# A change to a kernel

A Trainium2 kernel in raw Bass. Each change is traced through the code before it is run; then its result is given, and at the end why.

## The inputs

From the reference program:

~~~python
kernel_name = 'mk_macaron_d1_jaxref_r8_bf0d4b'
_drawn_inputs = setup_inputs
def setup_inputs(seed: int=0):
    np.random.seed(seed)
    _w = jnp.asarray
    def _L0_attn_setup():
        import jax, jax.numpy as jnp
        import numpy as np
        DIM = 128
        HEADS = 16
        HEAD_DIM = 64
        WINDOW = 64
        key = jax.random.key(seed)
        ks = jax.random.split(key, 9)
        s = lambda fan_in: 1.0 / np.sqrt(fan_in)
        x = jax.random.normal(ks[0], (2, 256, DIM), dtype=jnp.float32)
        W1 = jax.random.uniform(ks[1], (DIM, DIM), jnp.float32, -s(DIM), s(DIM))
        b1 = jax.random.uniform(ks[2], (DIM,), jnp.float32, -s(DIM), s(DIM))
        W2 = jax.random.uniform(ks[3], (DIM, DIM), jnp.float32, -s(DIM), s(DIM))
        b2 = jax.random.uniform(ks[4], (DIM,), jnp.float32, -s(DIM), s(DIM))
        Wg = jax.random.uniform(ks[5], (3 * HEADS * HEAD_DIM, DIM), jnp.float32, -s(DIM), s(DIM))
        bg = jax.random.uniform(ks[6], (3 * HEADS * HEAD_DIM,), jnp.float32, -s(DIM), s(DIM))
        Wo = jax.random.uniform(ks[7], (DIM, HEADS * HEAD_DIM), jnp.float32, -s(HEADS * HEAD_DIM), s(HEADS * HEAD_DIM))
        bo = jax.random.uniform(ks[8], (DIM,), jnp.float32, -s(HEADS * HEAD_DIM), s(HEADS * HEAD_DIM))
        return {'x': x, 'W1': W1, 'b1': b1, 'W2': W2, 'b2': b2, 'Wg': Wg, 'bg': bg, 'Wo': Wo, 'bo': bo}
    _L0_attn_in = _L0_attn_setup()
    def _L0_ffn_setup():
        import jax, jax.numpy as jnp
        import numpy as np
        DIM = 128
        HIDDEN = 384
        SCALE = 1.0 / 127.0
        def _dequant(w_int, dtype):
            return w_int.astype(dtype) * jnp.asarray(SCALE, dtype)
        key = jax.random.key(seed)
        k_x, k_g, k_u, k_d = jax.random.split(key, 4)
        x = jax.random.normal(k_x, (4, 256, DIM), dtype=jnp.float32)
        w_gate = jax.random.randint(k_g, (HIDDEN, DIM), -127, 128, dtype=jnp.int32)
        w_up = jax.random.randint(k_u, (HIDDEN, DIM), -127, 128, dtype=jnp.int32)
        w_down = jax.random.randint(k_d, (DIM, HIDDEN), -127, 128, dtype=jnp.int32)
        return {'x': x, 'w_gate': w_gate, 'w_up': w_up, 'w_down': w_down}
    _L0_ffn_in = _L0_ffn_setup()
    _d = {'L0_attn_x': _L0_attn_in['x'], 'L0_attn_W1': _L0_attn_in['W1'], 'L0_attn_b1': _L0_attn_in['b1'], 'L0_attn_W2': _L0_attn_in['W2'], 'L0_attn_b2': _L0_attn_in['b2'], 'L0_attn_Wg': _L0_attn_in['Wg'], 'L0_attn_bg': _L0_attn_in['bg'], 'L0_attn_Wo': _L0_attn_in['Wo'], 'L0_attn_bo': _L0_attn_in['bo'], 'L0_ffn_w_gate': _L0_ffn_in['w_gate'], 'L0_ffn_w_up': _L0_ffn_in['w_up'], 'L0_ffn_w_down': _L0_ffn_in['w_down']}
    _x0 = _d['L0_attn_x']
    _d['L0_attn_x'] = jax.random.normal(jax.random.fold_in(jax.random.key(seed), 1), (4, 1024, 128), dtype=_x0.dtype)
    del _x0
    return _d
def setup_inputs(seed=0):
    import zlib
    import numpy as np
    out = dict(_drawn_inputs(seed))
    spreads = {}
    factors = {'L0_attn_W1': 8.0,
     'L0_attn_b1': 8.0,
     'L0_attn_W2': 8.0,
     'L0_attn_b2': 8.0,
     'L0_attn_Wg': 8.0,
     'L0_attn_bg': 8.0,
     'L0_attn_Wo': 8.0,
     'L0_attn_bo': 8.0}
    for name, (base, spread) in spreads.items():
        noise = np.random.default_rng([zlib.crc32(name.encode()), seed]).standard_normal(out[name].shape)
        drawn = base * np.exp(spread * noise) if base else spread * noise
        out[name] = jnp.asarray(drawn.astype(out[name].dtype))
    for name, factor in factors.items():
        out[name] = (out[name] * factor).astype(out[name].dtype)
    return out
~~~

## The kernel

This version passes the check below. Parts that the changes do not touch are left out, as marked.

~~~python
from contextlib import ExitStack
import concourse.bass as bass
from concourse import mybir
F32 = mybir.dt.float32
F32R = mybir.dt.float32r
BF16 = mybir.dt.bfloat16
I32 = mybir.dt.int32
ALU = mybir.AluOpType
ACT = mybir.ActivationFunctionType
AX = mybir.AxisListType
P = 128
BANK = 512
MASKED = -3.0e38
EPS = 1e-5
class Tally:
    def __init__(self, sem, events, step=1):
        self.sem, self.events, self.step = sem, list(events), step
        self.per_pass = len(self.events) * step
    def after(self, event, turn):
        return (turn + 1) * self.per_pass + (self.events.index(event) + 1) * self.step
    def before(self, event, turn):
        return turn * self.per_pass + (self.events.index(event) + 1) * self.step
def macaron(nc, x, w1t, b1, w2t, b2, wqkvt, bqk, bv, wot, bo, wgatet, wupt, wdownt, out):
    TOK, D = x.shape
    BATCH, N = 4, TOK // 4
    DH, WINDOW = 64, 64
    PAIRS = wot.shape[0] // P
    TURNS = BATCH * PAIRS
    HID = wgatet.shape[1]
    HB = HID // P
    FS = 1.0 / 127.0
    CH = 512
    CHUNKS = TOK // CH
    CT = CH // P
    assert D == P and N == 1024 and CH == BANK
    STEPS = N // P
# ... lines 37 to 42 left out
    T_LAG, PV_LAG = 3, 5
    HEADS = "AB"
    SCORE = (0, 2)
    TRANSPOSED = (4, 5)
    ATTEND = 6
    MISC = 7
    ATTEND_AT = {5: 0, 7: 1, 1: 2, 3: 3}
    OUTPUTS = {6: "o0", 0: "o1", 2: "o2", 4: "o3"}
    JOBS = {1: "v0", 2: "k0", 3: "v1", 4: "k1", 5: "q0", 6: "q1"}
    FIRST = {"k0": 4, "k1": 5, "q0": 6, "q1": 3}
    JOB_ORDER = list(JOBS.values())
    T_BANK = {"ln1": 1, "ln2": 7}
    DOWN = 0
    WORK = 7
    hidden_keys = [(q * P + WINDOW, w) for q, w in zip(at_step, width)]
    EARLY = [lo >= BANK for lo, _ in hidden_keys]
    with ExitStack() as ctx:
        def sb(name, shape, dt=F32):
            return ctx.enter_context(nc.sbuf_tensor(name, shape, dt))
        def sem(name):
            return ctx.enter_context(nc.semaphore(name))
# ... lines 64 to 69 left out
        bqk_sb = sb("bqk_sb", [P, PAIRS, 2])
        bv_sb = sb("bv_sb", [P, PAIRS])
# ... lines 72 to 77 left out
        xres = sb("xres", [P, TOK // P * D])
# ... lines 79 to 87 left out
        wq_sb = probs[3][:].rearrange("p h n -> p (h n)")[:, 0:PAIRS * P]
# ... lines 89 to 96 left out
        LNS = ["ln1", "ln2"]
        xn = {"ln1": [sb(f"xn_ln1{k}", [P, CT, D]) for k in range(2)], "ln2": [sb("xn_ln2", [P, CT, D])]}
        stats = {ln: [sb(f"stats_{ln}{k}", [P, CT, 6]) for k in range(2)] for ln in LNS}
        mv = {ln: [sb(f"mv_{ln}{k}", [P, CT, 2]) for k in range(3)] for ln in LNS}
        rstd = {ln: [sb(f"rstd_{ln}{k}", [P, CT]) for k in range(3)] for ln in LNS}
# ... lines 102 to 105 left out
        wk_raw = vs[1][:].rearrange("p k d -> p (k d)")
        w_parts = (kt[1], kt[0])
        h_parts = qt[1]
        h_dram = nc.dram_tensor("h_split", [P, 2, TOK], F32, kind="Internal").ap()
        w_dram = nc.dram_tensor("w_split", [P, 2, 2, PAIRS * P], F32, kind="Internal").ap()
# ... lines 111 to 115 left out
        bvx = vs[0]
        banks = ctx.enter_context(nc.psum_tensor("banks", [P, 8, BANK], F32))
        ints_loaded = sem("ints_loaded")
        x_loaded = [sem(f"x_loaded{k}") for k in range(3)]
        loaded = sem("loaded")
# ... lines 121 to 124 left out
        bq_scaled = sem("bq_scaled")
        bvx_ready = sem("bvx_ready")
# ... lines 127 to 130 left out
        w_high = sem("w_high")
        w_low = sem("w_low")
        w_stored = sem("w_stored")
# ... lines 134 to 137 left out
        def phase(name, lns):
            t = Phase()
            T = lambda n, ev, step=1: Tally(sem(f"{name}_{n}"), ev, step)
# ... lines 141 to 159 left out
        pa, pd = phase("a", LNS), phase("d", LNS[:1])
        T = lambda n, ev, step=1: Tally(sem(n), ev, step)
# ... lines 162 to 170 left out
        def taker(c, g):
            return int(g == 2) if c % 2 else g % 2
# ... lines 173 to 198 left out
        def done(eng, tally, event, t):
            if t >= 0:
                eng.wait_ge(tally.sem, tally.after(event, t))
        def chunk(t):
            return slice(t * CH, (t + 1) * CH)
        def give_credits(eng, name):
            for t in credits[name]:
                eng.sem_inc(t.sem, t.per_pass)
        def half(h):
            return slice(DH * h, DH * h + DH)
        def back(i, c, lag):
            return (i, c - lag) if c >= lag else (i - 1, c - lag + STEPS)
        def two_back(i, c):
            p = c // 2
            return (p - 2, i) if p >= 2 else (p + 2, i - 1)
        def last_pair(i, p):
            return (p - 1, i) if p else (STEPS // 2 - 1, i - 1)
        def job_turn(job, i):
            return i + 1 if job[0] in "kq" else i - 1 if job in ("o1", "o2", "o3") else i
        def runs(job, carry, more):
            return more if job[0] in "kq" else carry or job not in ("o1", "o2", "o3")
        block = ctx.enter_context(nc.Block())
        @block.sync
        def _(sp):
# ... lines 223 to 227 left out
            for dst, src in ((iload[:, 0:HID], wgatet), (iload[:, HID:2 * HID], wupt),
                             (iload[:, 2 * HID:3 * HID].rearrange("p (j n) -> p j n", j=HB), wdownt.rearrange("(j p) n -> p j n", p=P))):
                sp.dma_start(dst, src).then_inc(ints_loaded, 16)
            for k in (1, 2):
                sp.dma_start(resident[:, x_parts[k], :], x_src[:, x_parts[k], :]).then_inc(x_loaded[k], 16)
            for dst, src in (
                (w1_sb[:], w1t), (w2_sb[:], w2t), (b1_sb[:], b1), (b2_sb[:], b2),
                (bqk_sb[:], bqk.rearrange("p (g t) -> p g t", t=2)), (bv_sb[:], bv),
                (wo_sb[:], wot.rearrange("(g p) n -> p g n", p=P)), (bo_row[:], bo), (wq_sb, wqkvt[:, 0:PAIRS * P]), (wk_raw, wqkvt[:, PAIRS * P:2 * PAIRS * P]),
            ):
                sp.dma_start(dst, src).then_inc(loaded, 16)
            w_src = wqkvt.rearrange("p (t g n) -> p t g n", t=3, n=P)
            def load_slots(n, r):
                h_at = sp.snap((n // PAIRS) * N) if not isinstance(n, int) else 0
                g_at = sp.snap(n % PAIRS) if not isinstance(n, int) else n
                if not isinstance(n, int):
                    sp.wait_ge(proj_v.sem, proj_v.after("v1", n - 2))
                    sp.wait_ge(qk_done.sem, qk_done.after("q1", n - 2))
                if not (isinstance(n, int) and n == 0):
                    sp.wait_ge(slots.sem, slots.after("b", n - 1))
                sp.dma_start(hslot[r][:], h_sb[:, bass.ds(h_at, N)]).then_inc(slots.sem, 16)
                sp.dma_start(wslot[r][:, 2 - 2 * r, :].unsqueeze(1), w_src[:, 2, bass.ds(g_at, 1), :]).then_inc(slots.sem, 16)
                sp.dma_start(bslot[r][:].unsqueeze(1), bqk_sb[:, bass.ds(g_at, 1), :]).then_inc(slots.sem, 16)
            def store_rows(t):
                sp.wait_ge(pa.h_low.sem, pa.h_low.after("h", t))
                for k in range(2):
                    sp.dma_start(h_dram[:, k, chunk(t)], h_parts[k][:, t % 2 * CH:(t % 2 + 1) * CH].bitcast(F32)).then_inc(h_stored[t % 2], 16)
            def load_parts(n):
                h_at = sp.snap((n // PAIRS) * N) if not isinstance(n, int) else 0
                g_at = sp.snap((n % PAIRS) * P) if not isinstance(n, int) else n * P
                if not isinstance(n, int):
                    sp.wait_ge(proj_qk.sem, proj_qk.after("q1", n - 1))
                    sp.wait_ge(parts.sem, parts.after("w", n - 2))
                for k in range(2):
                    sp.dma_start(hsplit[k].bitcast(F32), h_dram[:, k, bass.ds(h_at, N)]).then_inc(parts.sem, 16)
                sp.dma_start(wsplit[:].bitcast(F32), w_dram[:, :, :, bass.ds(g_at, P)]).then_inc(parts.sem, 16)
            sp.wait_ge(bq_scaled, 2)
            for j, src in enumerate((wq_sb, wk_raw)):
                sp.dma_start(wslot[0][:, j, :], src[:, 0:P]).then_inc(first_slot, 16)
            for j in range(2):
                sp.wait_ge(w_low, j + 1)
                for k in range(2):
                    sp.dma_start(w_dram[:, j, k, :], w_parts[j][k][:].bitcast(F32)).then_inc(w_stored, 16)
            store_rows(0)
            store_rows(1)
            sp.wait_ge(pa.h.sem, pa.h.after("h", N // CH - 1))
            load_slots(0, 0)
            load_slots(1, 1)
            for t in range(2, CHUNKS - 2):
                store_rows(t)
            sp.wait_ge(pa.gu.sem, pa.gu.after(f"u{HB - 1}", CHUNKS - 1))
            sp.wait_ge(w_stored, 16 * 4)
            for k in range(2):
                sp.wait_ge(h_stored[k], 16 * (CHUNKS - 2))
            load_parts(1)
            for t in range(CHUNKS - 2, CHUNKS):
                store_rows(t)
            for k in range(2):
                sp.wait_ge(h_stored[k], 16 * CHUNKS)
            def value_halves(n, r):
                sp.wait_ge(v_done.sem, v_done.after("v1", n))
                sp.wait_ge(attended.sem, attended.after(STEPS // 2 - 1, n - 1))
                for h in range(2):
                    sp.dma_start(vh[half(h), :, half(h)], vs[r][0:DH, 1:STEPS, half(h)]).then_inc(halves.sem, 16)
            sp.wait_ge(zeroed, 1)
            sp.wait_ge(pa.h.sem, pa.h.after("h", CHUNKS - 1))
# ... lines 294 to 301 left out
            with sp.Fori(0, CHUNKS) as t:
                at = sp.snap(t * CT)
                sp.wait_ge(pd.x1.sem, pd.x1.after("x", t))
                sp.dma_start(out_dst[:, bass.ds(at, CT), :], resident[:, bass.ds(at, CT), :]).then_inc(stored, 16)
            sp.wait_ge(stored, 16 * CHUNKS)
        @block.gpsimd
        def _(pool):
# ... lines 309 to 318 left out
            def rstd_of(ph, ln, t):
                done(pool, ph.stat[ln], f"a{CT - 1}", t)
                done(pool, ph.norm[ln], "n3", t - 3)
                pool.sem_inc(idle, 1)
                nc.gpsimd.tensor_scalar(veps[ln][:], mv[ln][t % 3][:, :, 1], EPS, None, ALU.add).then_inc(ph.rstd[ln].sem, 1)
                done(pool, ph.rstd[ln], "e", t)
                nc.gpsimd.tensor_tensor(rstd[ln][t % 3][:], veps[ln][:], mhalf[:], ALU.pow).then_inc(ph.rstd[ln].sem, 1)
            def layernorm(ph, t):
                done(pool, ph.rstd["ln1"], "r", t)
                done(pool, ph.tr["ln1"], "t", t - 2)
                pool.sem_inc(idle, 1)
                for k in range(CT):
                    nc.gpsimd.tensor_scalar(xn["ln1"][t % 2][:, k, :], xres[:, t * CH + k * D:t * CH + (k + 1) * D], mv["ln1"][t % 3][:, k, 0:1],
                                            rstd["ln1"][t % 3][:, k:k + 1], ALU.subtract, ALU.mult).then_inc(ph.norm["ln1"].sem, 1)
            def add_bias(t):
                if t == 0:
                    pool.wait_ge(bo_done, 2)
                done(pool, pa.norm["ln2"], "n3", t)
                here = xres[:, chunk(t)].rearrange("p (k d) -> p k d", d=D)
                nc.gpsimd.tensor_tensor(here, here, bo_all[:].unsqueeze(1).to_broadcast([P, CT, P]), ALU.add).then_inc(pa.biased.sem, 1)
            def feed_forward(ph):
                for t in range(3):
                    rstd_of(ph, "ln1", t)
                    if t < 2:
                        layernorm(ph, t)
                if ph is pa:
                    nc.gpsimd.memset(vh[:], 0.0).then_inc(zeroed, 1)
                for t in range(CHUNKS + 2):
                    if ph is pa and 0 <= t - 2 < CHUNKS:
                        rstd_of(pa, "ln2", t - 2)
                    if t + 2 < CHUNKS:
                        layernorm(ph, t + 2)
                    if ph is pa and 0 <= t - 2 < CHUNKS:
                        add_bias(t - 2)
                    if t + 3 < CHUNKS:
                        rstd_of(ph, "ln1", t + 3)
            feed_forward(pa)
            def normalise(c, i):
                pool.wait_ge(inverted.sem, inverted.after(c, i))
                pool.sem_inc(idle, 1)
                for h in range(2):
                    here = probs[c][:, h, 0:fulls[c] * P]
                    last = nc.gpsimd.tensor_scalar(here, here, recips[:, c, h:h + 1], None, ALU.mult)
                    if shared[c]:
                        last = nc.gpsimd.tensor_scalar(ends[c][:, half(h)], probs[c][:, h, fulls[c] * P:width[c]], recips[:, c, h:h + 1], None, ALU.mult)
                    last.then_inc(normed.sem, 1)
            with pool.Fori(0, TURNS) as i:
                for c in range(STEPS):
                    normalise(c, i)
            feed_forward(pd)
        @block.scalar
        def _(act):
            give_credits(act, "scalar")
            def queries_keys(name, n, r, bank=MISC):
                kind, j = name[0], int(name[1])
                act.wait_ge(proj_qk.sem, proj_qk.after(name, n))
                nc.scalar.activation((qt if kind == "q" else kt)[r][0][:, j * BANK:(j + 1) * BANK], banks[:, bank, :], ACT.Identity,
                                     bias=bslot[r][:, 0:1] if kind == "q" else bslot[r][:, 1:2]).then_inc(qk_high.sem, 1)
            def copy_transposed(ph, ln, t):
                done(act, ph.tr[ln], "t", t)
                if ln == "ln1":
                    done(act, ph.gu, f"u{HB - 1}", t - 2)
                    nc.scalar.activation(xth[t % 2][:, 0, :], banks[:, T_BANK[ln], :], ACT.Copy).then_inc(ph.copied[ln].sem, 1)
                else:
                    done(act, ph.m1, "m", t - 1)
                    nc.scalar.activation(x2t[:], banks[:, T_BANK[ln], :], ACT.Copy).then_inc(ph.copied[ln].sem, 1)
            def silus(ph, t):
                for j in range(HB):
                    done(act, ph.gu, f"g{j}", t)
                    done(act, ph.hid, f"h{j}", t - 1)
                    nc.scalar.activation(gated[:, j, :], banks[:, 1 + j, :], ACT.Silu, scale=FS).then_inc(ph.silu.sem, 1)
            def inner(t):
                done(act, pa.m1, "m", t)
                done(act, pa.m2, "m", t - 1)
                nc.scalar.activation(y1[:], banks[:, T_BANK["ln2"], :], ACT.Silu, bias=b1_sb[:]).then_inc(pa.y1.sem, 1)
            def hidden_state(t):
                done(act, pa.m2, "m", t)
                nc.scalar.activation(h_sb[:, chunk(t)], banks[:, T_BANK["ln2"], :], ACT.Identity, bias=b2_sb[:]).then_inc(pa.h.sem, 1)
                act.wait_ge(pa.h.sem, pa.h.after("h", t))
                if t >= 2:
                    act.wait_ge(h_stored[t % 2], 16 * 2 * (t // 2))
                nc.scalar.activation(h_parts[0][:, t % 2 * CH:(t % 2 + 1) * CH], h_sb[:, chunk(t)], ACT.Copy).then_inc(pa.h_high.sem, 1)
            def weight_parts():
                act.wait_ge(bq_scaled, 2)
                act.wait_ge(loaded, 16 * 10)
                for j, src in enumerate((wq_sb, wk_raw)):
                    nc.scalar.activation(w_parts[j][0][:], src, ACT.Copy).then_inc(w_high, 1)
            def feed_forward(ph):
                if ph is pa:
                    copy_transposed(ph, "ln1", 0)
                for t in range(CHUNKS + 3):
                    if t < CHUNKS:
                        silus(ph, t)
                    if ph is pa and t == 0:
                        act.wait_ge(bo_done, 1)
                        nc.scalar.activation(bo_all[:], banks[:, WORK, 0:P], ACT.Copy).then_inc(bo_done, 1)
                    if ph is pa and t == 1:
                        weight_parts()
                    if ph is pa and 0 <= t - 3 < CHUNKS:
                        hidden_state(t - 3)
                    if t + 1 < CHUNKS:
                        copy_transposed(ph, "ln1", t + 1)
                    if ph is pa and 0 <= t - 2 < CHUNKS:
                        if t - 2 == CHUNKS - 1:
                            queries_keys("q0", 0, 0, FIRST["q0"])
                        copy_transposed(pa, "ln2", t - 2)
                        if t - 2 == CHUNKS - 2:
                            act.wait_ge(w_stored, 16 * 4)
                            queries_keys("k0", 0, 0, FIRST["k0"])
                        if t - 2 == CHUNKS - 1:
                            queries_keys("q1", 0, 0, FIRST["q1"])
                        inner(t - 2)
                        if t - 2 == CHUNKS - 2:
                            queries_keys("k1", 0, 0, FIRST["k1"])
                        if t - 2 == CHUNKS - 1:
                            act.wait_ge(pa.y1.sem, pa.y1.after("y", t - 2))
                            nc.scalar.activation(spare[:], b1_sb[:], ACT.Exp, scale=0.0).then_inc(table, 1)
            feed_forward(pa)
            def exps(c, i):
                act.wait_ge(turned.sem, turned.after((c, groups[c] - 1), i - 1))
                for h in range(2):
                    act.wait_ge(maxed.sem, maxed.after(f"{c}{HEADS[h]}", i))
                    src = banks[:, SCORE[h]:SCORE[h] + 2, :].rearrange("p b n -> p (b n)")[:, 0:width[c]]
                    nc.scalar.activation(probs[c][:, h, :], src, ACT.Exp, bias=negmax[:, c, h:h + 1],
                                         accum_out=sums[:, c, h:h + 1]).then_inc(exped.sem, 1)
            def take(c, g, i):
                act.wait_ge(turned.sem, turned.after((c, g), i))
                act.wait_ge(attended.sem, attended.after(*two_back(i, c)))
                w = min(4, turns_in[c] - 4 * g)
                nc.scalar.activation(probst[c // 2 % 2][:, 4 * g:4 * g + w, c % 2 * P:(c % 2 + 1) * P],
                                     banks[:, TRANSPOSED[g % 2], 0:w * P].rearrange("p (t q) -> p t q", q=P), ACT.Copy).then_inc(taken[0].sem, 1)
            def attention_out(p, i):
                act.wait_ge(attended.sem, attended.after(p, i))
                act.wait_ge(wo_done.sem, wo_done.after(f"o{p}", i - 1))
                nc.scalar.activation(attn[:, p, :], banks[:, ATTEND, 0:2 * P], ACT.Copy).then_inc(attn_out.sem, 1)
            def step(c, i, r, carry=True, more=True):
                ti, tc = back(i, c, T_LAG)
                turning = carry or c >= T_LAG
                mine = [g for g in range(groups[tc]) if turning and taker(tc, g) == 0]
                for g in mine:
                    if g < 2:
                        take(tc, g, ti)
                exps(c, i)
                if c in ATTEND_AT and (carry or c >= PV_LAG):
                    for g in mine:
                        if g >= 2:
                            take(tc, g, ti)
                    attention_out(ATTEND_AT[c], i if c >= PV_LAG else i - 1)
                job = JOBS.get(c, "none")
                if job[0] in "kq" and runs(job, carry, more):
                    queries_keys(job, job_turn(job, i), 1 - r if job_turn(job, 0) else r)
                if c not in ATTEND_AT or not (carry or c >= PV_LAG):
                    for g in mine:
                        if g >= 2:
                            take(tc, g, ti)
            for c in range(STEPS):
                if c == 1:
                    for k in range(2):
                        act.wait_ge(h_stored[k], 16 * CHUNKS)
                step(c, 0, 0, carry=False)
            with act.Fori(0, TURNS // 2 - 1) as i2:
                for c in range(STEPS):
                    step(c, i2 * 2 + 1, 1)
                for c in range(STEPS):
                    step(c, i2 * 2 + 2, 0)
            for c in range(STEPS):
                step(c, TURNS - 1, 1, more=False)
            for c in range(PV_LAG):
                if c < T_LAG:
# ... lines 488 to 490 left out
                if c == 2:
                    copy_transposed(pd, "ln1", 0)
                if c in ATTEND_AT:
                    attention_out(ATTEND_AT[c], TURNS - 1)
            feed_forward(pd)
        @block.vector
        def _(dve):
            give_credits(dve, "vector")
            nc.vector.memset(ones_row[:], 1.0).then_inc(consts, 1)
            nc.vector.memset(bvx[:], 1.0).then_inc(consts, 1)
            dve.wait_ge(consts, 2)
            def statistics(ph, ln, t):
                done(dve, ph.norm[ln], "n3", t - 3)
                if ln == "ln2":
                    done(dve, ph.x1, "x", t)
                for k in range(CT):
                    nc.vector.bn_stats(stats[ln][t % 2][:, k, :], xres[:, t * CH + k * D:t * CH + (k + 1) * D]).then_inc(ph.stat[ln].sem, 1)
                done(dve, ph.stat[ln], f"s{CT - 1}", t)
                for k in range(CT):
                    nc.vector.bn_aggr(mv[ln][t % 3][:, k, :], stats[ln][t % 2][:, k, :]).then_inc(ph.stat[ln].sem, 1)
            def layernorm2(t):
                done(dve, pa.tr["ln2"], "t", t - 1)
                done(dve, pa.rstd["ln2"], "r", t)
                for k in range(CT):
                    last = nc.vector.tensor_scalar(xn["ln2"][0][:, k, :], xres[:, t * CH + k * D:t * CH + (k + 1) * D], mv["ln2"][t % 3][:, k, 0:1],
                                                   rstd["ln2"][t % 3][:, k:k + 1], ALU.subtract, ALU.mult)
                last.then_inc(pa.norm["ln2"].sem, 1)
            def low(ph, t):
                done(dve, ph.copied["ln1"], "c", t)
                done(dve, ph.gu, f"u{HB - 1}", t - 2)
                nc.vector.tensor_tensor(xth[t % 2][:, 1, :], banks[:, T_BANK["ln1"], :], xth[t % 2][:, 0, :], ALU.subtract).then_inc(ph.xlo.sem, 1)
            def gate(ph, t):
                for j in range(HB):
                    done(dve, ph.silu, f"g{j}", t)
                    done(dve, ph.gu, f"u{j}", t)
                    done(dve, ph.down, "d", t - 2)
                    nc.vector.tensor_tensor(hidden[t % 2][:, j, :], gated[:, j, :], banks[:, 1 + HB + j, :], ALU.mult).then_inc(ph.hid.sem, 1)
            def residual(ph, t):
                done(dve, ph.down, "d", t)
                here = xres[:, chunk(t)]
                nc.vector.scalar_tensor_tensor(out=here, in0=banks[:, DOWN, :], scalar=0.5 * FS * FS, in1=here,
                                               op0=ALU.mult, op1=ALU.add).then_inc(ph.x1.sem, 1)
            def weight_rests():
                for j, src in enumerate((wq_sb, wk_raw)):
                    dve.wait_ge(w_high, j + 1)
                    nc.vector.tensor_tensor(w_parts[j][1][:], src, w_parts[j][0][:], ALU.subtract).then_inc(w_low, 1)
            def row_rests(t):
                done(dve, pa.h_high, "h", t)
                if t >= 2:
                    dve.wait_ge(h_stored[t % 2], 16 * 2 * (t // 2))
                cols = slice(t % 2 * CH, (t % 2 + 1) * CH)
                nc.vector.tensor_tensor(h_parts[1][:, cols], h_sb[:, chunk(t)], h_parts[0][:, cols], ALU.subtract).then_inc(pa.h_low.sem, 1)
            def queries_keys_low(name, n, r, bank=MISC):
                kind, j = name[0], int(name[1])
                dve.wait_ge(qk_high.sem, qk_high.after(name, n))
                high, low = (t[:, j * BANK:(j + 1) * BANK] for t in (qt if kind == "q" else kt)[r])
                nc.vector.scalar_tensor_tensor(out=low, in0=banks[:, bank, :], scalar=bslot[r][:, 0:1] if kind == "q" else bslot[r][:, 1:2],
                                               in1=high, op0=ALU.add, op1=ALU.subtract).then_inc(qk_done.sem, 1)
            def feed_forward(ph):
                if ph is pa:
                    for t in range(3):
                        dve.wait_ge(x_loaded[t], 16)
                        statistics(ph, "ln1", t)
                        if t == 0:
                            dve.wait_ge(ints_loaded, 16 * 3)
                            nc.vector.tensor_copy(wff[:], iload[:, 0:2 * HID].rearrange("p (j n) -> p j n", n=P)).then_inc(weights_ready, 1)
                            nc.vector.tensor_copy(wdn[:], iload[:, 2 * HID:3 * HID].rearrange("p (j n) -> p j n", n=P)).then_inc(weights_ready, 1)
                if ph is pa:
                    low(ph, 0)
                    dve.wait_ge(loaded, 16 * 10)
                    for g in range(PAIRS):
                        nc.vector.tensor_scalar(bvx[:, g, :], bvx[:, g, :], bv_sb[:, g:g + 1], None, ALU.mult).then_inc(bvx_ready, 1)
                    nc.vector.tensor_scalar(bqk_sb[:, :, 0], bqk_sb[:, :, 0], DH ** -0.5, None, ALU.mult).then_inc(bq_scaled, 1)
                    nc.vector.tensor_scalar(wq_sb, wq_sb, DH ** -0.5, None, ALU.mult).then_inc(bq_scaled, 1)
                for t in range(CHUNKS + 2):
                    if t < CHUNKS:
                        gate(ph, t)
                    if ph is pa and 0 <= t - 2 < CHUNKS:
                        layernorm2(t - 2)
                    if t + 1 < CHUNKS:
                        low(ph, t + 1)
                    if t + 3 < CHUNKS:
                        statistics(ph, "ln1", t + 3)
                    if 0 <= t - 1 < CHUNKS:
                        residual(ph, t - 1)
                        if ph is pa:
                            statistics(pa, "ln2", t - 1)
                        if ph is pa and t == 2:
                            weight_rests()
                        if ph is pa and 3 <= t <= CHUNKS:
                            row_rests(t - 3)
                        if ph is pa and t == CHUNKS:
                            queries_keys_low("k0", 0, 0, FIRST["k0"])
                            queries_keys_low("k1", 0, 0, FIRST["k1"])
            feed_forward(pa)
            def row_max(c, i):
                lo, hi = hidden_keys[c]
                rows = banks[:, SCORE[0]:SCORE[0] + 4, :].rearrange("p (h b) n -> p h (b n)", h=2)
                dve.wait_ge(scored.sem, scored.after(f"{c}m" if EARLY[c] else f"{c}B", i))
                for heads in ([slice(0, 2)] if lo < BANK < hi else [slice(0, 1), slice(1, 2)]):
                    here = rows[:, heads, lo:hi]
                    hidden = mask[:, 0:hi - lo].unsqueeze(1).to_broadcast([P, here.shape[1], hi - lo])
                    last = nc.vector.tensor_tensor(here, here, hidden, ALU.add)
                last.then_inc(masked.sem, 1)
                dve.wait_ge(masked.sem, masked.after(c, i))
                for h in range(2):
                    dve.wait_ge(scored.sem, scored.after(f"{c}{HEADS[h]}", i))
                    nc.vector.tensor_reduce(negmax[:, c, h:h + 1], rows[:, h, 0:hi], AX.X, ALU.max, negate=True).then_inc(maxed.sem, 1)
            def invert(c, i):
                dve.wait_ge(exped.sem, exped.after(f"{c}B", i))
                nc.vector.reciprocal(recips[:, c, :], sums[:, c, :]).then_inc(inverted.sem, 1)
            def take(c, g, i):
                dve.wait_ge(turned.sem, turned.after((c, g), i))
                dve.wait_ge(attended.sem, attended.after(*two_back(i, c)))
                w = min(4, turns_in[c] - 4 * g)
                nc.vector.tensor_copy(probst[c // 2 % 2][:, 4 * g:4 * g + w, c % 2 * P:(c % 2 + 1) * P],
                                      banks[:, TRANSPOSED[g % 2], 0:w * P].rearrange("p (t q) -> p t q", q=P)).then_inc(taken[1].sem, 1)
            def values(name, n, r):
                j = int(name[1])
                dve.wait_ge(proj_v.sem, proj_v.after(name, n))
                nc.vector.tensor_copy(vs[r][:, 4 * j:4 * j + 4, :].rearrange("p m d -> p (m d)"), banks[:, MISC, :]).then_inc(v_done.sem, 1)
            def add_output(name, i):
                j = int(name[1])
                first, second = at_step[2 * j:2 * j + 2]
                at = (i // PAIRS) * STEPS + first
                at = at if isinstance(at, int) else dve.snap(at)
                dve.wait_ge(wo_done.sem, wo_done.after(name, i))
                dve.wait_ge(wo_added.sem, wo_added.after(name, i - 1))
                here = xres[:].rearrange("p (k d) -> p k d", d=P)[:, bass.ds(at, 2, step=second - first), :]
                nc.vector.tensor_tensor(here, banks[:, ATTEND, 2 * P:4 * P].rearrange("p (k d) -> p k d", d=P), here, ALU.add).then_inc(wo_added.sem, 1)
            def evict(job, i, r, carry, more):
                if not runs(job, carry, more):
                    return
                if job[0] == "o":
                    if not carry:
                        done(dve, pa.biased, "b", CHUNKS - 1)
                    add_output(job, job_turn(job, i))
                elif job[0] == "v":
                    values(job, i, r)
                else:
                    queries_keys_low(job, job_turn(job, i), 1 - r if job_turn(job, 0) else r)
            def step(c, i, r, carry=True, more=True):
                ti, tc = back(i, c, T_LAG)
                turning = carry or c >= T_LAG
                row_max(c, i)
                for g in range(groups[tc]):
                    if turning and taker(tc, g) == 1:
                        take(tc, g, ti)
                job = JOBS.get(c, "none")
                if job[0] == "v":
                    evict(job, i, r, carry, more)
                invert(c, i)
                if c in OUTPUTS:
                    evict(OUTPUTS[c], i, r, carry, more)
                if job[0] in "kq":
                    evict(job, i, r, carry, more)
            queries_keys_low("q0", 0, 0, FIRST["q0"])
            queries_keys_low("q1", 0, 0, FIRST["q1"])
            for c in range(STEPS):
                if c == 1:
                    for t in range(CHUNKS - 2, CHUNKS):
                        row_rests(t)
                step(c, 0, 0, carry=False)
            with dve.Fori(0, TURNS // 2 - 1) as i2:
                for c in range(STEPS):
                    step(c, i2 * 2 + 1, 1)
                for c in range(STEPS):
                    step(c, i2 * 2 + 2, 0)
            for c in range(STEPS):
                step(c, TURNS - 1, 1, more=False)
            for t in range(3):
                statistics(pd, "ln1", t)
            for c in range(PV_LAG):
                if c < T_LAG:
                    for g in range(groups[c + STEPS - T_LAG]):
                        if taker(c + STEPS - T_LAG, g) == 1:
                            take(c + STEPS - T_LAG, g, TURNS - 1)
                if c == 3:
                    low(pd, 0)
                if c in OUTPUTS:
                    add_output(OUTPUTS[c], TURNS - 1)
            dve.wait_ge(wo_added.sem, wo_added.after("o3", TURNS - 1))
            feed_forward(pd)
        @block.tensor
        def _(pe):
            give_credits(pe, "tensor")
            mm = nc.tensor.matmul
            def transposed(ph, ln, t):
                if ln == "ln1":
                    done(pe, ph.norm[ln], "n3", t)
                    done(pe, ph.silu, "g0", t - 1)
                    src = xn[ln][t % 2]
                else:
                    done(pe, ph.norm[ln], "n3", t)
                    done(pe, pa.h, "h", t - 1)
                    src = xn[ln][0]
                for k in range(CT):
                    last = nc.tensor.transpose(banks[:, T_BANK[ln], k * P:(k + 1) * P], src[:, k, :], ident[:])
                last.then_inc(ph.tr[ln].sem, 1)
            def gate_up(ph, t):
                done(pe, ph.xlo, "l", t)
                for j in range(2 * HB):
                    if j < HB:
                        done(pe, ph.silu, f"g{j}", t - 1)
                    else:
                        done(pe, ph.hid, f"h{j - HB}", t - 1)
                    if ph is pd and t == 0 and 1 + j == ATTEND:
                        pe.wait_ge(wo_added.sem, wo_added.after("o3", TURNS - 1))
                    mm(banks[:, 1 + j, :], wff[:, j, :], xth[t % 2][:, 0, :], start=True, stop=False)
                    mm(banks[:, 1 + j, :], wff[:, j, :], xth[t % 2][:, 1, :], start=False, stop=True).then_inc(ph.gu.sem, 1)
            def down(ph, t):
                done(pe, ph.hid, f"h{HB - 1}", t)
                done(pe, ph.x1, "x", t - 1)
                for k in range(CT):
                    for j in range(HB):
                        last = mm(banks[:, DOWN, k * P:(k + 1) * P], hidden[t % 2][:, j, k * P:(k + 1) * P], wdn[:, j, :],
                                  start=(j == 0), stop=(j == HB - 1))
                    if k == 1 and ph is pa and 0 <= t - 1 < CHUNKS:
                        transposed(pa, "ln2", t - 1)
                last.then_inc(ph.down.sem, 1)
            def inner(t):
                done(pe, pa.copied["ln2"], "c", t)
                mm(banks[:, T_BANK["ln2"], :], w1_sb[:], x2t[:], start=True, stop=True).then_inc(pa.m1.sem, 1)
            def outer(t):
                done(pe, pa.y1, "y", t)
                mm(banks[:, T_BANK["ln2"], :], w2_sb[:], y1[:], start=True, stop=True).then_inc(pa.m2.sem, 1)
            def project(name, n, r, bank=MISC):
# ... lines 718 to 728 left out
                if kind == "v":
                    for m in range(4):
                        toks = slice((4 * j + m) * P, (4 * j + m + 1) * P)
                        last = mm(bank[:, m * P:(m + 1) * P], hslot[r][:, toks], wslot[r][:, 2 - 2 * r, :], start=True, stop=True)
                elif whole:
                    last = mm(bank, wslot[0][:, "qk".index(kind), :], hslot[r][:, j * BANK:(j + 1) * BANK], start=True, stop=True)
                else:
                    for t, (sw, sh) in enumerate(((0, 0), (0, 1), (1, 0))):
                        last = mm(bank, wsplit[:, "qk".index(kind), sw, :], hsplit[sh][:, j * BANK:(j + 1) * BANK], start=t == 0, stop=t == 2)
                last.then_inc((proj_v if kind == "v" else proj_qk).sem, 1)
            def feed_forward(ph):
                if ph is pa:
                    transposed(ph, "ln1", 0)
                    pe.wait_ge(weights_ready, 2)
                for t in range(CHUNKS + 3):
                    if t < CHUNKS:
                        gate_up(ph, t)
                    if ph is pa and t == 0:
                        pe.wait_ge(loaded, 16 * 10)
                        pe.wait_ge(consts, 2)
                        pe.wait_ge(bvx_ready, PAIRS)
                        for g in range(PAIRS):
                            mm(banks[:, WORK, 0:P], bvx[:, g, :], wo_sb[:, g, :], start=(g == 0), stop=False)
                        mm(banks[:, WORK, 0:P], ones_row[:], bo_row[:], start=False, stop=True).then_inc(bo_done, 1)
                    if ph is pa and t == 2:
                        pe.wait_ge(bo_done, 2)
                    if ph is pa and 0 <= t - 3 < CHUNKS:
                        outer(t - 3)
                    if t + 1 < CHUNKS:
                        transposed(ph, "ln1", t + 1)
                    if 0 <= t - 1 < CHUNKS:
                        down(ph, t - 1)
                        if ph is pa and t == CHUNKS:
                            project("k0", 0, 0, FIRST["k0"])
                    elif ph is pa and 0 <= t - 2 < CHUNKS:
                        project("q0", 0, 0, FIRST["q0"])
                        transposed(pa, "ln2", t - 2)
                        project("q1", 0, 0, FIRST["q1"])
                    if ph is pa and 0 <= t - 2 < CHUNKS:
                        inner(t - 2)
                    if ph is pa and t == CHUNKS:
                        project("k1", 0, 0, FIRST["k1"])
            pe.wait_ge(gp_const, 5)
            feed_forward(pa)
            def misc_read(job, n):
                if job[0] in "kq":
                    pe.wait_ge(qk_done.sem, qk_done.after(job, n))
                else:
                    pe.wait_ge(v_done.sem, v_done.after(job, n))
            def output(name, i):
                j = int(name[1])
                g_at = (i % PAIRS) * P
                g_at = g_at if isinstance(g_at, int) else pe.snap(g_at)
                pe.wait_ge(attn_out.sem, attn_out.after(j, i))
                w = wo_sb[:].rearrange("p g n -> p (g n)")[:, bass.ds(g_at, P)]
                for b in range(2):
                    last = mm(banks[:, ATTEND, (2 + b) * P:(3 + b) * P], attn[:, j, b * P:(b + 1) * P], w, start=True, stop=True)
                last.then_inc(wo_done.sem, 1)
# ... lines 787 to 843 left out
            def turns_of(c, i, gs):
                for g in gs:
                    if g < groups[c]:
                        turn(c, g, i)
            def step(c, i, r, carry=True, more=True):
                ti, tc = back(i, c, T_LAG)
                turning = carry or c >= T_LAG
                attending = c in ATTEND_AT and (carry or c >= PV_LAG)
                score(c, i, r)
                if turning:
                    turns_of(tc, ti, (0, 1))
                job = JOBS.get(c, "none")
                if c in JOBS and runs(job, carry, more):
                    k = JOB_ORDER.index(job)
                    earlier = [name for name in JOB_ORDER[:k] if runs(name, carry, more)]
                    name, t = (earlier[-1], i) if earlier else (JOB_ORDER[-1], i - 1)
                    misc_read(name, job_turn(name, t))
                    if not carry and k == 0:
                        done(pe, pa.h, "h", CHUNKS - 1)
                    project(job, job_turn(job, i), 1 - r if job_turn(job, 0) else r)
                if turning and attending:
                    turns_of(tc, ti, (2, 3))
                if attending:
                    attend(ATTEND_AT[c], *((i, r) if c >= PV_LAG else (i - 1, 1 - r)))
                if c in OUTPUTS and runs(OUTPUTS[c], carry, more):
                    output(OUTPUTS[c], job_turn(OUTPUTS[c], i))
                if turning and not attending:
                    turns_of(tc, ti, (2, 3))
# ... lines 872 to 892 left out
def kernel(L0_attn_x, L0_attn_W1, L0_attn_b1, L0_attn_W2, L0_attn_b2, L0_attn_Wg, L0_attn_bg, L0_attn_Wo, L0_attn_bo,
# ... lines 894 to 910 left out
    for name, a in arrays.items():
        feed[f"in_{name}"] = np.ascontiguousarray(a)
        args.append(nc.dram_tensor(f"in_{name}", a.shape, mybir.dt.from_np(a.dtype), kind="ExternalInput").ap())
    out = nc.dram_tensor("y", arrays["x"].shape, F32, kind="ExternalOutput").ap()
# ... lines 915 to 918 left out
~~~

## The check

Each version is built for the chip and then run in the instruction-level simulator with its race detector on. The run must end, and the outputs must be finite and agree with the reference within bounds. A version can fail by a data race, a semaphore race, a deadlock, NaN or inf, wrong values, a read of memory that it has not written, or a refusal by the build. The simulator fills memory that was never written with NaN and refuses most reads of bytes that still belong to an earlier tile.

## Change 1, to the kernel above

~~~diff
--- before.py
+++ after.py
@@ -264,10 +264,6 @@
             sp.wait_ge(bq_scaled, 2)
             for j, src in enumerate((wq_sb, wk_raw)):
                 sp.dma_start(wslot[0][:, j, :], src[:, 0:P]).then_inc(first_slot, 16)
-            for j in range(2):
-                sp.wait_ge(w_low, j + 1)
-                for k in range(2):
-                    sp.dma_start(w_dram[:, j, k, :], w_parts[j][k][:].bitcast(F32)).then_inc(w_stored, 16)
             store_rows(0)
             store_rows(1)
             sp.wait_ge(pa.h.sem, pa.h.after("h", N // CH - 1))
@@ -275,6 +271,11 @@
             load_slots(1, 1)
             for t in range(2, CHUNKS - 2):
                 store_rows(t)
+                if t == 4:
+                    for j in range(2):
+                        sp.wait_ge(w_low, 2 * j + 2)
+                        for k in range(2):
+                            sp.dma_start(w_dram[:, j, k, :], w_parts[j][k][:].bitcast(F32)).then_inc(w_stored, 16)
             sp.wait_ge(pa.gu.sem, pa.gu.after(f"u{HB - 1}", CHUNKS - 1))
             sp.wait_ge(w_stored, 16 * 4)
             for k in range(2):
@@ -339,7 +340,7 @@
             def feed_forward(ph):
                 for t in range(3):
                     rstd_of(ph, "ln1", t)
-                    if t < 2:
+                    if t == 1 or (t == 0 and ph is pd):
                         layernorm(ph, t)
                 if ph is pa:
                     nc.gpsimd.memset(vh[:], 0.0).then_inc(zeroed, 1)
@@ -398,22 +399,22 @@
                 if t >= 2:
                     act.wait_ge(h_stored[t % 2], 16 * 2 * (t // 2))
                 nc.scalar.activation(h_parts[0][:, t % 2 * CH:(t % 2 + 1) * CH], h_sb[:, chunk(t)], ACT.Copy).then_inc(pa.h_high.sem, 1)
-            def weight_parts():
+            def weight_parts(k):
                 act.wait_ge(bq_scaled, 2)
                 act.wait_ge(loaded, 16 * 10)
-                for j, src in enumerate((wq_sb, wk_raw)):
-                    nc.scalar.activation(w_parts[j][0][:], src, ACT.Copy).then_inc(w_high, 1)
+                j, cols = k // 2, slice(k % 2 * BANK, (k % 2 + 1) * BANK)
+                nc.scalar.activation(w_parts[j][0][:, cols], (wq_sb, wk_raw)[j][:, cols], ACT.Copy).then_inc(w_high, 1)
             def feed_forward(ph):
                 if ph is pa:
                     copy_transposed(ph, "ln1", 0)
                 for t in range(CHUNKS + 3):
                     if t < CHUNKS:
                         silus(ph, t)
-                    if ph is pa and t == 0:
+                    if ph is pa and t == 1:
                         act.wait_ge(bo_done, 1)
                         nc.scalar.activation(bo_all[:], banks[:, WORK, 0:P], ACT.Copy).then_inc(bo_done, 1)
-                    if ph is pa and t == 1:
-                        weight_parts()
+                    if ph is pa and 2 <= t < 6:
+                        weight_parts(t - 2)
                     if ph is pa and 0 <= t - 3 < CHUNKS:
                         hidden_state(t - 3)
                     if t + 1 < CHUNKS:
@@ -472,7 +473,7 @@
                         if g >= 2:
                             take(tc, g, ti)
             for c in range(STEPS):
-                if c == 1:
+                if c == 2:
                     for k in range(2):
                         act.wait_ge(h_stored[k], 16 * CHUNKS)
                 step(c, 0, 0, carry=False)
@@ -515,6 +516,11 @@
                     last = nc.vector.tensor_scalar(xn["ln2"][0][:, k, :], xres[:, t * CH + k * D:t * CH + (k + 1) * D], mv["ln2"][t % 3][:, k, 0:1],
                                                    rstd["ln2"][t % 3][:, k:k + 1], ALU.subtract, ALU.mult)
                 last.then_inc(pa.norm["ln2"].sem, 1)
+            def first_layernorm():
+                done(dve, pa.rstd["ln1"], "r", 0)
+                for k in range(CT):
+                    nc.vector.tensor_scalar(xn["ln1"][0][:, k, :], xres[:, k * D:(k + 1) * D], mv["ln1"][0][:, k, 0:1],
+                                            rstd["ln1"][0][:, k:k + 1], ALU.subtract, ALU.mult).then_inc(pa.norm["ln1"].sem, 1)
             def low(ph, t):
                 done(dve, ph.copied["ln1"], "c", t)
                 done(dve, ph.gu, f"u{HB - 1}", t - 2)
@@ -530,10 +536,10 @@
                 here = xres[:, chunk(t)]
                 nc.vector.scalar_tensor_tensor(out=here, in0=banks[:, DOWN, :], scalar=0.5 * FS * FS, in1=here,
                                                op0=ALU.mult, op1=ALU.add).then_inc(ph.x1.sem, 1)
-            def weight_rests():
-                for j, src in enumerate((wq_sb, wk_raw)):
-                    dve.wait_ge(w_high, j + 1)
-                    nc.vector.tensor_tensor(w_parts[j][1][:], src, w_parts[j][0][:], ALU.subtract).then_inc(w_low, 1)
+            def weight_rests(k):
+                dve.wait_ge(w_high, k + 1)
+                j, cols = k // 2, slice(k % 2 * BANK, (k % 2 + 1) * BANK)
+                nc.vector.tensor_tensor(w_parts[j][1][:, cols], (wq_sb, wk_raw)[j][:, cols], w_parts[j][0][:, cols], ALU.subtract).then_inc(w_low, 1)
             def row_rests(t):
                 done(dve, pa.h_high, "h", t)
                 if t >= 2:
@@ -551,17 +557,13 @@
                     for t in range(3):
                         dve.wait_ge(x_loaded[t], 16)
                         statistics(ph, "ln1", t)
+                        if t == 1:
+                            low(ph, 0)
                         if t == 0:
+                            first_layernorm()
                             dve.wait_ge(ints_loaded, 16 * 3)
                             nc.vector.tensor_copy(wff[:], iload[:, 0:2 * HID].rearrange("p (j n) -> p j n", n=P)).then_inc(weights_ready, 1)
                             nc.vector.tensor_copy(wdn[:], iload[:, 2 * HID:3 * HID].rearrange("p (j n) -> p j n", n=P)).then_inc(weights_ready, 1)
-                if ph is pa:
-                    low(ph, 0)
-                    dve.wait_ge(loaded, 16 * 10)
-                    for g in range(PAIRS):
-                        nc.vector.tensor_scalar(bvx[:, g, :], bvx[:, g, :], bv_sb[:, g:g + 1], None, ALU.mult).then_inc(bvx_ready, 1)
-                    nc.vector.tensor_scalar(bqk_sb[:, :, 0], bqk_sb[:, :, 0], DH ** -0.5, None, ALU.mult).then_inc(bq_scaled, 1)
-                    nc.vector.tensor_scalar(wq_sb, wq_sb, DH ** -0.5, None, ALU.mult).then_inc(bq_scaled, 1)
                 for t in range(CHUNKS + 2):
                     if t < CHUNKS:
                         gate(ph, t)
@@ -571,12 +573,18 @@
                         low(ph, t + 1)
                     if t + 3 < CHUNKS:
                         statistics(ph, "ln1", t + 3)
+                    if ph is pa and t == 0:
+                        dve.wait_ge(loaded, 16 * 10)
+                        for g in range(PAIRS):
+                            nc.vector.tensor_scalar(bvx[:, g, :], bvx[:, g, :], bv_sb[:, g:g + 1], None, ALU.mult).then_inc(bvx_ready, 1)
+                        nc.vector.tensor_scalar(bqk_sb[:, :, 0], bqk_sb[:, :, 0], DH ** -0.5, None, ALU.mult).then_inc(bq_scaled, 1)
+                        nc.vector.tensor_scalar(wq_sb, wq_sb, DH ** -0.5, None, ALU.mult).then_inc(bq_scaled, 1)
                     if 0 <= t - 1 < CHUNKS:
                         residual(ph, t - 1)
                         if ph is pa:
                             statistics(pa, "ln2", t - 1)
-                        if ph is pa and t == 2:
-                            weight_rests()
+                        if ph is pa and 3 <= t < 7:
+                            weight_rests(t - 3)
                         if ph is pa and 3 <= t <= CHUNKS:
                             row_rests(t - 3)
                         if ph is pa and t == CHUNKS:
@@ -647,10 +655,9 @@
             queries_keys_low("q0", 0, 0, FIRST["q0"])
             queries_keys_low("q1", 0, 0, FIRST["q1"])
             for c in range(STEPS):
-                if c == 1:
-                    for t in range(CHUNKS - 2, CHUNKS):
-                        row_rests(t)
                 step(c, 0, 0, carry=False)
+                if c in (0, 1):
+                    row_rests(CHUNKS - 2 + c)
             with dve.Fori(0, TURNS // 2 - 1) as i2:
                 for c in range(STEPS):
                     step(c, i2 * 2 + 1, 1)
@@ -743,7 +750,7 @@
                 for t in range(CHUNKS + 3):
                     if t < CHUNKS:
                         gate_up(ph, t)
-                    if ph is pa and t == 0:
+                    if ph is pa and t == 1:
                         pe.wait_ge(loaded, 16 * 10)
                         pe.wait_ge(consts, 2)
                         pe.wait_ge(bvx_ready, PAIRS)
~~~

### Trace

1. Hunks in order.
- SP: the `w_dram` stores move from before `store_rows(0)` to after `store_rows(4)`, with waits `w_low` 2 and 4.
- Pool: phase a drops `layernorm(pa, 0)`.
- Act: `weight_parts(k)` now does one 512-column piece at t = 2..5. The `bo_all` copy moves to t = 1. The wait for all `h_stored` moves from step 1 to step 2.
- DVE: `first_layernorm` is added, writing `xn["ln1"][0]` and raising `pa.norm["ln1"]`. `weight_rests(k)` runs at t = 3..6, and `low(pa, 0)` sits between statistics 1 and 2. The `bvx`, `bqk_sb` and `wq_sb` scaling moves into t = 0. `row_rests(6)` follows step 0 and `row_rests(7)` follows step 1.
- PE: the `bo` matmuls into bank 7 move to t = 1.
Constants: CHUNKS = 8, CT = 4, PAIRS = 8, HB = 3.

2. Who makes chunk 0's normalised rows? DVE waits `pa.rstd["ln1"]` "r" of 0. Pool reaches this after stat "a3" of 0, which DVE issued just before. Pool needs nothing from DVE beyond that, so there is no cycle. The wait also covers DVE's own `mv[0]` writes, since pool waited for them before computing. `xres` chunk 0 is covered by `x_loaded[0]`. The operands are SBUF fp32 with [P,1] scalars, legal for DVE.

3. Can `norm["ln1"]` be raised out of turn, now that two engines increment it? PE's wait for "n3" of 0 needs one credit pass plus four increments. Pool's first increments are those of `layernorm(pa, 1)`, behind `rstd_of(1)`, which waits stat "a3" of 1. DVE issues statistics(1) after `first_layernorm()`, and the Trainium skill's PSUM page states that the VectorE queue is strict FIFO. The kernel likewise signals only the last of several DVE instructions in `layernorm2`. Pool's increments 5..8 therefore follow DVE's 1..4. The lines that place the credit are left out; if it is in pool's own preamble, it precedes pool's `rstd_of(0)` and so precedes DVE's increments.

4. Does pool lose a wait with the removed call? `layernorm(pa, 0)` held `done(... "r", 0)`. Next, `rstd_of(1)` rewrites `veps` while `pow` of 0 might still read it. But "a3" of 1 follows DVE's wait for "r" of 0, so `pow` of 0 is complete. `layernorm(2)` rewrites `xn[0]` only after `tr` "t" of 0. `rstd_of(3)` and statistics(3) wait "n3" of 0 before reusing slot 0 of `rstd` and `mv`. In phase d both t = 0 and t = 1 still run on pool.

5. Does the early `low(pa, 0)` block DVE? It waits `copied` of 0, from Act, from PE's transpose of 0, from "n3" of 0 already issued by DVE. PE first waits `gp_const` 5, which comes from left-out setup code. Statistics(2) then follows and releases pool's `rstd_of(2)`. PE's `weights_ready` wait is met by the two copies in DVE's t = 0 branch, ahead of this.

6. Startup loop, t = 0. DVE does gate(0), low(1), statistics(3), then the scaling. gate(0) needs gate_up(0) and silus(0). low(1) needs Act's copy of 1, at the end of Act's t = 0, and PE's transpose of 1, at the end of PE's gate_up(0) trip. Neither needs `bvx_ready` now. The scaling waits `loaded` 160 and raises `bvx_ready` to 8 and `bq_scaled` to 2.

7. t = 1. PE runs gate_up(1), then waits `bvx_ready` 8 and writes bank 7. Act runs silus(1), waits `bo_done` 1 and copies to `bo_all`, then copies transpose 2. gate_up(1) needs only silus(0), gate(0) and low(1). Does another writer reach bank 7 first? `transposed(pa, "ln2", 0)` is inside `down(pa, 1)`, at loop t = 2, behind `pe.wait_ge(bo_done, 2)`. gate_up(2), which stands before that wait, needs low(2), and so Act's copy of 2, which comes after the bias copy in Act's queue: no circle. Pool's `add_bias(0)` has its own wait for 2.

8. Is some input load read sooner than its wait? Act's b1_sb is first read in `inner(0)` at Act's t = 2, and `weight_parts(0)` in that same trip precedes it with `loaded` 160. PE reads w1_sb at t = 2, after its wait at t = 1. SP's first-slot copies still wait `bq_scaled` 2.

9. Weight pieces. k = 0,1 cover `wq_sb` columns 0:512 and 512:1024; k = 2,3 cover `wk_raw`. Act makes pieces at t = 2,3,4,5 and DVE makes the rests at t = 3,4,5,6 after `w_high` k+1. Act's FIFO makes each count name one piece. `w_low` 2 means j = 0 is complete, and 4 means j = 1 is complete. All 1024 columns are written before the DMA reads them.

10. Can SP stall there? store_rows(4) waits for `row_rests(4)`, which DVE runs at t = 7, later than `weight_rests(3)` at t = 6. So `w_low` is already 4. Act's need for `w_stored` 64 is at t = 8, before it writes `kt[0]`, while row_rests(4) needs only Act's `hidden_state(4)` at t = 7. hidden_state(5) at t = 8 needs `h_stored[1]` 64, from stores 1 and 3, before the moved block. hidden_state(6) needs `h_stored[0]` 96, including store 4, already issued. No cycle closes.

11. Are the sources held long enough? `wq_sb` lives in `probs[3]`, first written by exps(3) in attention. `wk_raw` lives in `vs[1]`, first written for turn 1. `kt[0]` is guarded by `w_stored`; its low half follows `qk_high`. `kt[1]` is first rewritten at attention step 2, after this. `bvx` is `vs[0]`, rewritten by v0 long after PE's read at t = 1. Some aliases of other buffers are left out and are not guessed at.

12. Does the shifted `row_rests(7)` deadlock with Act? `h_stored[1]` reaches 128 after store_rows(7), which needs DVE past step 1. DVE's step 1 needs `exped` "1B"; Act runs step 1 before its wait at c == 2, so that is met. v0's projection and scores for step 1 come from PE, whose printed waits at that step (`qk_done` q1 and `pa.h` of 7) are already met. The score body is left out.

13. Is `qt[1]`, which holds `h_parts`, overwritten early? q0 for turn 1 is written at Act's step 5 and k0 goes to `kt[1]` at step 2; both follow Act's wait for 128. DVE's low parts follow `qk_high`. `row_rests(6)` waits `h_stored[0]` 96 and `row_rests(7)` waits 96 on the other, both met by stores up to 5. SP issues `load_parts(1)` before store 6, reading only batch 0, chunks 0 and 1, so the later store costs it nothing.

14. Weighing: every moved wait still has its producer ahead, and no count changed without its partner. The riskiest new access is DVE's write of `xn["ln1"][0]` with increments on a semaphore that pool also raises; it is closed by pool's `done(pool, ph.stat[ln], f"a{CT - 1}", t)` for t = 1 together with DVE's order. The forecast is that the version passes, with residual doubt in the left-out credit lists and aliases.

Verdict before the run: it passes the check (chance of passing: 85 in 100).

### Result

The version passed the check. It also gave the right result on a Trainium2 chip.

## Why change 1 passed

A near version deadlocked:

~~~text
DeadlockException: Deadlock detected!
simulate(): machine quiescent with 18 timeline(s) still parked — deadlock:
  Core 0: DVE waits for ACT, ACT waits for SP, SP waits for DVE.
  The program has branches, so an instruction said to be still to come may never run.
  Core 0: DVE is stuck at I-2033 (Reciprocal, kernel.py:609): exped (Sem165) is 18 and must be >= 20. ACT I-867 (Activation, kernel.py:443) would add 1, but comes 1 instruction after I-866, where ACT is stuck; 61 more instructions would add to it.
[cut]
~~~

From that version to this one:

~~~diff
--- before.py
+++ after.py
@@ -474,5 +474,5 @@
                             take(tc, g, ti)
             for c in range(STEPS):
-                if c == 1:
+                if c == 2:
                     for k in range(2):
                         act.wait_ge(h_stored[k], 16 * CHUNKS)
~~~

The place that could most easily have broken is the order around the last row rests. DVE now issues `row_rests(CHUNKS - 2 + c)` after `step(c, 0, 0, carry=False)`, so `row_rests(7)` comes only after DVE's step 1. That step holds `invert(1, 0)`, which waits for both exponentials of ACT's step 1. SP issues `store_rows(7)` only after `row_rests(7)`, and ACT waits for `h_stored[k]` to reach 128, which needs that store.

The line that keeps this right is `if c == 2:` before ACT's wait. ACT then issues `exps(1, 0)` first, DVE passes step 1, and SP stores row chunk 7.

The near version had `if c == 1:`. Its message closes the ring: DVE waits for ACT, ACT for SP, SP for DVE. DVE stands at the `Reciprocal` with `exped` at 18 and 20 needed: 16 of credit plus two from step 0, against 16 plus four. The missing two are the exponentials behind ACT's wait. That the parked ACT instruction is the `h_stored` wait is likely, as the shown part does not name the semaphore.

In the kernel before the change both rests stood ahead of DVE's step 1, so ACT's wait at `c == 1` was safe. The deciding rule comes from the code: a wait must not precede, on its engine, work that its own producer needs.

The trace in hindsight. Step 12 decided it: `h_stored[1]` reaches 128 only once DVE is past step 1, and ACT runs step 1 before its wait at `c == 2`. Step 14 ranked the write of `xn["ln1"][0]` as riskiest, while the near version broke at step 12's place.

Step 10 is false in "row_rests(4) needs only Act's `hidden_state(4)`": it also waits for `h_stored[0]` to reach 64, from stores 0 and 2, both issued before the moved block, so the conclusion stands.

Step 3's credit placement, step 5's `gp_const`, step 11's aliases and step 12's score body rested on left-out lines. The pass shows no simulator failure from them in this version.

To carry over. When work is moved to after a step on one engine, follow its result through every engine to each wait on it, and check that the wait does not stand ahead of instructions which that same step needs.
